# A change to a kernel

A Trainium2 kernel in Tile for eight cores. Each change is traced through the code before it is run; then its result is given, and at the end why.

## The inputs

From the reference program:

~~~python
kernel_name = 'mk_adaln_d1_jaxref_r8_755656'
~~~

The reference program's inputs, by name, type and shape, before any split over the cores:

~~~text
L0_attn_x: bfloat16 [4, 1024, 128]
L0_attn_gamma1: bfloat16 [128]
L0_attn_beta1: bfloat16 [128]
L0_attn_wq: bfloat16 [128, 16, 8]
L0_attn_wk: bfloat16 [128, 16, 8]
L0_attn_wv: bfloat16 [128, 16, 8]
L0_attn_wo: bfloat16 [16, 8, 128]
L0_attn_w1: bfloat16 [128, 512]
L0_attn_b1: bfloat16 [512]
L0_attn_w2: bfloat16 [512, 128]
L0_attn_b2: bfloat16 [128]
L0_ffn_norm_scale: bfloat16 [128]
L0_ffn_w_router: bfloat16 [8, 128]
L0_ffn_w_up: bfloat16 [8, 704, 128]
L0_ffn_w_down: bfloat16 [8, 128, 352]
L0_c: bfloat16 [4, 128]
L0_wmod: bfloat16 [128, 768]
~~~

## The kernel

This version passes the check below.

~~~python
import concourse.bass as bass
import concourse.tile as tile
from concourse import mybir
from concourse.kernels.custom_comms.operand import get_peer_info
from concourse.libnrt import PhysicalAddress, logical_to_physical_core_id
from concourse.replica_groups import get_hbm_peer
F32 = mybir.dt.float32
I32 = mybir.dt.int32
BF = mybir.dt.bfloat16
ACT = mybir.ActivationFunctionType
ALU = mybir.AluOpType
ET = mybir.EngineType
GROUP = [list(range(8))]
AXY = ("core_a", "core_b", "hbm")
def input_shard_spec():
    return {
        "L0_attn_x": (("core_a", "core_b"), "hbm", None),
        "L0_c": (("core_a", "core_b"), None),
        "L0_ffn_w_up": (AXY, None, None),
        "L0_ffn_w_down": (AXY, None, None),
    }
def kernel(tc, ins, outs):
    nc = tc.nc
    out = outs[0]
    E, H, F, NE = 128, 352, 512, 8
    HM, HT = 256, H - 256
    DN = 5 * E
    WM, WW = DN + 2 * HM, DN + 2 * H
    from contextlib import ExitStack
    with ExitStack() as ctx:
        const = ctx.enter_context(tc.tile_pool(name="const", bufs=1))
        work = ctx.enter_context(tc.tile_pool(name="work", bufs=1))
        rot = ctx.enter_context(tc.tile_pool(name="rot", bufs=4))
        sp = ctx.enter_context(tc.tile_pool(name="sp", bufs=16))
        atp = ctx.enter_context(tc.tile_pool(name="atp", bufs=5))
        pf = ctx.enter_context(tc.tile_pool(name="pf", bufs=2, space=bass.MemoryType.PSUM))
        pg = ctx.enter_context(tc.tile_pool(name="pg", bufs=2, space=bass.MemoryType.PSUM))
        pv = ctx.enter_context(tc.tile_pool(name="pv", bufs=2, space=bass.MemoryType.PSUM))
        py = ctx.enter_context(tc.tile_pool(name="py", bufs=2, space=bass.MemoryType.PSUM))
        kvr = work.tile([128, 144], BF, name="kvr")
        wall = const.tile([128, NE, WM], BF, name="wall")
        wtail = const.tile([128, 2, NE, HT], BF, name="wtail")
        gath = [work.tile([128, 8, 2 * E], BF, name=f"gath{k}") for k in range(2)]
        cc = ctx.enter_context(tc.collective(
            replica_groups=GROUP, shared_outs=[kvr[:], wall[:], wtail[:], gath[0][:], gath[1][:]], sems=4))
        ctx.enter_context(tc.manual_schedule(engines={ET.PE, ET.Activation, ET.DVE, ET.Pool}))
        xt = const.tile([128, 4, E], BF, name="xt")
        nc.sync.dma_start(out=xt[:], in_=ins["L0_attn_x"][0].rearrange("(p j) e -> p j e", p=128))
        ccol = const.tile([128, 1], BF, name="ccol")
        nc.scalar.dma_start(out=ccol[:], in_=ins["L0_c"][:, :].rearrange("o e -> e o"))
        nc.scalar.preload_act_table(ACT.Gelu)
        wmod = const.tile([128, 768], BF, name="wmod")
        nc.sync.dma_start(out=wmod[:], in_=ins["L0_wmod"][:, :])
        vecs = const.tile([128, 7], BF, name="vecs")
        nc.sync.dma_start(out=vecs[:, 0:1], in_=ins["L0_attn_gamma1"][:].unsqueeze(1))
        nc.sync.dma_start(out=vecs[:, 1:2], in_=ins["L0_attn_beta1"][:].unsqueeze(1))
        nc.sync.dma_start(out=vecs[:, 2:3], in_=ins["L0_ffn_norm_scale"][:].unsqueeze(1))
        nu = const.tile([128, 2, 2, 128], BF, name="nu")
        nr = const.tile([96, 2, 128], BF, name="nr")
        upv = ins["L0_ffn_w_up"][0].rearrange("(k h) d -> h k d", k=2)
        nc.sync.dma_start(out=nu[:], in_=upv[0:256].rearrange("(p s) k d -> p k s d", s=2))
        nc.sync.dma_start(out=nr[:], in_=upv[256:352])
        wdn = const.tile([128, H], BF, name="wdn")
        nc.sync.dma_start(out=wdn[:], in_=ins["L0_ffn_w_down"][0])
        wdt = const.tile([128, 4, HT], BF, name="wdt")
        nc.sync.dma_start(out=wdt[:], in_=ins["L0_ffn_w_down"][0][:, HM:H].unsqueeze(1).broadcast_to([128, 4, HT]))
        wqkv = const.tile([128, 3, 128], BF, name="wqkv")
        nc.sync.dma_start(out=wqkv[:, 0, :], in_=ins["L0_attn_wk"][:, :, :].rearrange("e h d -> e (h d)"))
        nc.sync.dma_start(out=wqkv[:, 1, :], in_=ins["L0_attn_wv"][:, :, :].rearrange("e h d -> e (h d)"))
        nc.sync.dma_start(out=wqkv[:, 2, :], in_=ins["L0_attn_wq"][:, :, :].rearrange("e h d -> e (h d)"))
        wo = const.tile([128, E], BF, name="wo")
        nc.sync.dma_start(out=wo[:], in_=ins["L0_attn_wo"][:, :, :].rearrange("h d e -> (h d) e"))
        w1 = const.tile([128, F], BF, name="w1")
        nc.sync.dma_start(out=w1[:], in_=ins["L0_attn_w1"][:, :])
        nc.sync.dma_start(out=vecs[:, 3:7], in_=ins["L0_attn_b1"][:].rearrange("(k p) -> p k", p=128))
        w2 = const.tile([128, 4, E], BF, name="w2")
        nc.sync.dma_start(out=w2[:], in_=ins["L0_attn_w2"][:, :].rearrange("(k p) e -> p k e", p=128))
        b2 = const.tile([1, E], BF, name="b2")
        nc.sync.dma_start(out=b2[:], in_=ins["L0_attn_b2"][:].unsqueeze(0))
        wr = const.tile([8, 128], BF, name="wr")
        nc.sync.dma_start(out=wr[:], in_=ins["L0_ffn_w_router"][:, :])
        V, P, A, T = nc.vector, nc.gpsimd, nc.scalar, nc.tensor
        def identity(t):
            P.memset(t[:], 0.0)
            P.affine_select(out=t[:], in_=t[:], compare_op=ALU.not_equal, fill=1.0, base=0,
                            pattern=[[-1, 128]], channel_multiplier=1)
        def rsqrt(src, eps, n, name, scale=None):
            r = work.tile([128, n], F32, name=name)
            if scale is None:
                P.tensor_scalar(r[:], src, eps, None, ALU.add)
            else:
                P.tensor_scalar(r[:], src, scale, eps, ALU.mult, ALU.add)
            P.tensor_tensor(r[:], r[:], nhalf[:, 0:n], ALU.pow)
            return r
        def bn(src):
            st = rot.tile([128, 6], F32, name="bst")
            V.bn_stats(st[:], src)
            return st
        def tiles(g2):
            return (2 * g2, 2 * g2 + 1)
        def sl(g2):
            return slice(2 * g2, 2 * g2 + 2)
        def stats2(src, mv, g2):
            sts = [bn(src[:, j, :]) for j in tiles(g2)]
            for st, j in zip(sts, tiles(g2)):
                V.bn_aggr(mv[:, j, :], st[:])
        nhalf = const.tile([128, 4], F32, name="nhalf")
        P.memset(nhalf[:], -0.5)
        idb = const.tile([128, 128], BF, name="idb")
        identity(idb)
        vx = work.tile([128, 4, 129], BF, name="vx")
        P.memset(vx[:, :, 128:129], 1.0)
        ones = const.tile([1, 128], BF, name="ones")
        P.memset(ones[:], 1.0)
        two = const.tile([1, 128], BF, name="two")
        P.memset(two[:], 2.0)
        wown = const.tile([128, WW], BF, name="wown")
        bmask = const.tile([128, 128], F32, name="bmask")
        bm3 = bmask[:].rearrange("p (h d) -> p h d", d=8)
        sil = const.tile([128, 1], F32, name="sil")
        A.activation(sil[:], ccol[:], ACT.Tanh, scale=0.5)
        u = const.tile([128, 1], F32, name="u")
        uh = const.tile([128, 1], BF, name="uh")
        ul = const.tile([128, 1], BF, name="ul")
        mva = work.tile([128, 4, 2], F32, name="mva")
        mvb = work.tile([128, 4, 2], F32, name="mvb")
        st0, st1 = bn(xt[:, 0, :]), bn(xt[:, 1, :])
        V.bn_aggr(mva[:, 0, :], st0[:])
        V.scalar_tensor_tensor(u[:], sil[:], 1.0, ccol[:], ALU.add, ALU.mult)
        V.bn_aggr(mva[:, 1, :], st1[:])
        V.tensor_copy(uh[:], u[:])
        st2 = bn(xt[:, 2, :])
        V.tensor_tensor(ul[:], u[:], uh[:], ALU.subtract)
        st3 = bn(xt[:, 3, :])
        V.bn_aggr(mva[:, 2, :], st2[:])
        V.bn_aggr(mva[:, 3, :], st3[:])
        ras = [rsqrt(mva[:, sl(g2), 1], 4e-5, 2, f"ra{g2}", scale=4.0) for g2 in range(2)]
        P.memset(bmask[:], 1.0)
        P.affine_select(out=bm3, in_=bm3, compare_op=ALU.is_ge, fill=0.0, base=0,
                        pattern=[[-8, 16], [0, 8]], channel_multiplier=1)
        P.affine_select(out=bm3, in_=bm3, compare_op=ALU.is_ge, fill=0.0, base=7,
                        pattern=[[8, 16], [0, 8]], channel_multiplier=-1)
        uhb, ulb = uh[:].broadcast_to([128, 128]), ul[:].broadcast_to([128, 128])
        mod = const.tile([128, 6, 128], F32, name="mod")
        amul = const.tile([128, 2, 128], F32, name="amul")
        pm0 = pf.tile([128, 2, 128], F32, tag="f", name="pm0")
        pm0a = pv.tile([128, 128], F32, tag="m", name="pm0a")
        T.matmul(pm0a[:], ones[:], two[:], start=True, stop=False)
        T.matmul(pm0a[:], uhb, wmod[:, 128:256], start=False, stop=False)
        T.matmul(pm0a[:], ulb, wmod[:, 128:256], start=False, stop=True)
        T.matmul(pm0[:, 0, :], uhb, wmod[:, 0:128], start=True, stop=False)
        T.matmul(pm0[:, 0, :], ulb, wmod[:, 0:128], start=False, stop=True)
        A.activation(mod[:, 0, :], pm0[:, 0, :], ACT.Copy, scale=0.5)
        pm1 = pf.tile([128, 4, 128], F32, tag="f", name="pm1")
        T.matmul(pm1[:], uhb, wmod[:, 256:768], start=True, stop=False)
        T.matmul(pm1[:], ulb, wmod[:, 256:768], start=False, stop=True)
        A.activation(mod[:, 2:6, :], pm1[:], ACT.Copy, scale=0.5)
        sa, sb = mod[:, 0, :], mod[:, 3, :]
        vecf = const.tile([128, 7], F32, name="vecf")
        V.tensor_copy(vecf[:, 0:3], vecs[:, 0:3])
        gam, bet, nsc = vecf[:, 0:1], vecf[:, 1:2], vecf[:, 2:3]
        nsE = const.tile([128, 1], F32, name="nsE")
        V.tensor_scalar(nsE[:], nsc, E ** 0.5, None, ALU.mult)
        pw = pg.tile([128, 2 * H], BF, tag="m", name="pw")
        for k in range(2):
            for s in range(2):
                T.transpose(pw[:, (1 - k) * HM + 128 * s:(1 - k) * HM + 128 * s + 128], nu[:, k, s, :], idb[:])
            T.transpose(pw[:, 2 * HM + (1 - k) * HT:2 * HM + (2 - k) * HT], nr[:, k, :], idb[0:96, 0:96])
        A.activation(wown[:, DN:WW], pw[:], ACT.Copy, scale=nsE[:])
        pw2 = pv.tile([128, 5, 128], BF, tag="m", name="pw2")
        wdtf = wdt[:].rearrange("p a b -> p (a b)")
        for s in range(2):
            T.transpose(pw2[:, s, :], wdn[:, s:256:2], idb[:])
        for r in range(3):
            T.transpose(pw2[:, 2 + r, :], wdtf[:, 128 * r:128 * r + 128], idb[:])
        A.activation(wown[:, 0:DN], pw2[:].rearrange("p a b -> p (a b)"), ACT.Copy)
        h = work.tile([128, 4, E], F32, name="h")
        hn = work.tile([128, 4, E], BF, name="hn")
        l1T = work.tile([128, 4, 128], BF, name="l1T")
        kp = work.tile([128, 4, 128], BF, name="kp")
        def center(g2):
            ts = []
            for j in tiles(g2):
                t = rot.tile([128, E], F32, name="t1")
                V.scalar_tensor_tensor(t[:], xt[:, j, :], mva[:, j, 0:1], pm0a[:], ALU.subtract, ALU.mult)
                ts.append(t)
            return ts
        def make_h(g2, ts):
            for i, j in enumerate(tiles(g2)):
                V.scalar_tensor_tensor(h[:, j, :], ts[i][:], ras[g2][:, i:i + 1], sa, ALU.mult, ALU.add)
        t0 = center(0)
        make_h(0, t0)
        t1 = center(1)
        stats2(h, mvb, 0)
        make_h(1, t1)
        stats2(h, mvb, 1)
        rbs = [rsqrt(mvb[:, sl(g2), 1], 1e-6, 2, f"rb{g2}") for g2 in range(2)]
        pkvs = py.tile([128, 129], F32, tag="y", name="pkvs")
        def norm(dst, src, mv, r, g2):
            for i, j in enumerate(tiles(g2)):
                V.tensor_scalar(dst[:, j, :], src[:, j, :], mv[:, j, 0:1], r[:, i:i + 1], ALU.subtract, ALU.mult)
        def flip(dst, src, g2):
            pt = pf.tile([128, 2, 128], BF, tag="f", name="pt")
            for i, j in enumerate(tiles(g2)):
                T.transpose(pt[:, i, :], src[:, j, :], idb[:])
            V.tensor_scalar(dst[:, sl(g2), :], pt[:], gam, bet, ALU.mult, ALU.add)
        def kv(g2):
            pk = pv.tile([128, 2, 128], F32, tag="m", name="pk")
            pvv = pg.tile([128, 2, 128], F32, tag="m", name="pvv")
            for i, j in enumerate(tiles(g2)):
                T.matmul(pk[:, i, :], l1T[:, j, :], wqkv[:, 0, :], start=True, stop=True)
                T.matmul(pvv[:, i, :], l1T[:, j, :], wqkv[:, 1, :], start=True, stop=True)
            return pk, pvv
        def kv_out(g2, pkv):
            V.tensor_scalar(kp[:, sl(g2), :], pkv[0][:], 0.0, 0.001, ALU.max, ALU.add)
            A.activation(vx[:, sl(g2), 0:128], pkv[1][:], ACT.Copy)
        norm(hn, h, mvb, rbs[0], 0)
        flip(l1T, hn, 0)
        norm(hn, h, mvb, rbs[1], 1)
        pk0 = kv(0)
        kv_out(0, pk0)
        flip(l1T, hn, 1)
        pk1 = kv(1)
        for j in range(2):
            T.matmul(pkvs[:], kp[:, j, :], vx[:, j, :], start=(j == 0), stop=False)
        kv_out(1, pk1)
        for j in range(2, 4):
            T.matmul(pkvs[:], kp[:, j, :], vx[:, j, :], start=False, stop=(j == 3))
        kvm = work.tile([128, 144], BF, name="kvm")
        V.tensor_scalar(kvm[:, 128:144], bmask[:, 0:128:8], pkvs[:, 128:129], None, ALU.mult)
        V.tensor_tensor(kvm[:, 0:128], pkvs[:, 0:128], bmask[:], ALU.mult)
        for arm in tc.SwitchCoreId([ET.Pool], n=128):
            peer = get_hbm_peer(arm.pa)
            cc.remote_dma(kvr[:], kvm[:], remote_sem=cc.sems[0], pid=peer.peer_pid,
                          routing_id=peer.peer_routing_id, dma_engine_mask=peer.peer_dma_mask)
        cc.wait_inc(cc.sems[0], 16, acquire=[kvr[:]])
        winc = cc.remote_dma_broadcast_einops(wall[:], wown[:, 0:WM], remote_sem=cc.sems[1], repeat="R p f -> S p R f")
        winc += cc.remote_dma_broadcast_einops(wtail[:], wown[:, WM:WW].rearrange("p (k f) -> p k f", k=2),
                                               remote_sem=cc.sems[1], repeat="R p k f -> S p k R f")
        cc.wait_inc(cc.sems[1], winc, acquire=[wall[:], wtail[:]])
        P.memset(wall[0:32, 3:8:4, 4 * E:5 * E], 0.0)
        idf = const.tile([128, 128], F32, name="idf")
        identity(idf)
        qp = work.tile([128, 512], BF, name="qp")
        pns = [pf.tile([128, 2, 144], F32, tag="f", name="pn") for _ in range(2)]
        for g2 in range(2):
            pq = pg.tile([128, 256], F32, tag="m", name="pq")
            T.matmul(pq[:], wqkv[:, 2, :], l1T[:, sl(g2), :], start=True, stop=True)
            V.tensor_scalar(qp[:, 256 * g2:256 * g2 + 256], pq[:], 0.0, 0.001, ALU.max, ALU.add)
        for g2 in range(2):
            for k, w in enumerate((kvm, kvr)):
                for i, j in enumerate(tiles(g2)):
                    T.matmul(pns[g2][:, i, :], qp[:, 128 * j:128 * j + 128], w[:], start=(k == 0 and i == 0), stop=(k == 1),
                             skip_group_check=True)
        gmul = const.tile([128, 2, 128], F32, name="gmul")
        sgn = const.tile([128, 2, 128], F32, name="sgn")
        gv = mod[:, 2:6:3, :]
        V.tensor_scalar(sgn[:], gv, 0.0, 2.0, ALU.is_ge, ALU.mult)
        V.tensor_copy(vecf[:, 3:7], vecs[:, 3:7])
        V.tensor_scalar(sgn[:], sgn[:], -1.0, None, ALU.add)
        add1 = work.tile([128, 4, E], F32, name="add1")
        xa = work.tile([128, 4, E], F32, name="xa")
        mvc = work.tile([128, 4, 2], F32, name="mvc")
        mvd = work.tile([128, 4, 2], F32, name="mvd")
        att = work.tile([128, 4, 128], BF, name="att")
        attT = work.tile([128, 4, 128], BF, name="attT")
        an = work.tile([128, 4, E], BF, name="an")
        l2T = work.tile([128, 4, 128], BF, name="l2T")
        gT = work.tile([128, 4, 512], BF, name="gT")
        x2 = work.tile([128, 4, E], F32, name="x2")
        h2x = work.tile([128, 4, E + 2], F32, name="h2x")
        h2 = h2x[:, :, 0:E]
        P.memset(h2x[:, :, E:E + 1], (1e-6 * E) ** 0.5)
        xnT = work.tile([128, 512], BF, name="xnT")
        base = work.tile([128, 4, E], F32, name="base")
        HV = (0, 1)
        for g2 in HV:
            rden = rot.tile([128, 2, 16], F32, name="rden")
            V.reciprocal(rden[:], pns[g2][:, :, 128:144])
            V.tensor_tensor(
                att[:, sl(g2), :].rearrange("p a (h d) -> p a h d", d=8),
                pns[g2][:, :, 0:128].rearrange("p a (h d) -> p a h d", d=8),
                rden[:].unsqueeze(3).broadcast_to([128, 2, 16, 8]), ALU.mult)
        V.tensor_tensor(gmul[:], gv, sgn[:], ALU.mult)
        V.tensor_scalar(amul[:, 1, :], mod[:, 4, :], 1.0, None, ALU.add)
        gab, gbb = gmul[:, 0:1, :], gmul[:, 1:2, :]
        def keep_warm(n):
            dum = py.tile([128, 512], F32, tag="y", name="dum")
            for _ in range(n):
                T.matmul(dum[:], idb[:], w1[:], start=True, stop=True)
        def att_flip(g2):
            pat = pg.tile([128, 2, 128], BF, tag="m", name="pat")
            for i, j in enumerate(tiles(g2)):
                T.transpose(pat[:, i, :], att[:, j, :], idb[:])
            A.activation(attT[:, sl(g2), :], pat[:], ACT.Copy)
        def proj(g2):
            pa = pv.tile([128, 2, E], F32, tag="m", name="pa")
            for i, j in enumerate(tiles(g2)):
                T.matmul(pa[:, i, :], attT[:, j, :], wo[:], start=True, stop=True)
            return pa
        def add_on(g2, pa):
            V.tensor_tensor(add1[:, sl(g2), :], pa[:], h[:, sl(g2), :], ALU.add)
            stats2(add1, mvc, g2)
            return rsqrt(mvc[:, sl(g2), 1], 1e-6, 2, f"rc{g2}")
        att_flip(0)
        pa0 = proj(0)
        att_flip(1)
        pa1 = proj(1)
        rcs = [add_on(0, pa0)]
        V.scalar_tensor_tensor(gmul[:], gmul[:], 0.25, sgn[:], ALU.max, ALU.mult)
        rcs.append(add_on(1, pa1))
        keep_warm(4)
        for g2 in HV:
            P.tensor_tensor(xa[:, sl(g2), :], add1[:, sl(g2), :], gab.broadcast_to([128, 2, 128]), ALU.mult)
            P.tensor_tensor(xa[:, sl(g2), :], xa[:, sl(g2), :], xt[:, sl(g2), :], ALU.add)
        def up(g2, k):
            ph = (pg if k % 2 else pv).tile([128, 256], F32, tag="m", name="ph")
            T.matmul(ph[:], w1[:, 128 * k:128 * k + 128], l2T[:, sl(g2), :], start=True, stop=True)
            A.activation(gT[:, k, 256 * g2:256 * g2 + 256], ph[:], ACT.Gelu, bias=vecf[:, 3 + k:4 + k])
        def dn_bias():
            po = pf.tile([128, 2, E], F32, tag="f", name="po")
            for i in range(2):
                T.matmul(po[:, i, :], ones[:], b2[:], start=(i == 0), stop=False, skip_group_check=True)
            return po
        def dn(g2, k, po):
            for i, j in enumerate(tiles(g2)):
                T.matmul(po[:, i, :], gT[:, k, 128 * j:128 * j + 128], w2[:, k, :], start=False, stop=(k == 3),
                         skip_group_check=True)
        o2s = [work.tile([128, 2, E], F32, name=f"o2{g2}") for g2 in HV]
        norm(an, add1, mvc, rcs[0], 0)
        flip(l2T, an, 0)
        norm(an, add1, mvc, rcs[1], 1)
        for k in range(4):
            up(0, k)
        flip(l2T, an, 1)
        pwr = py.tile([128, 8], BF, tag="y", name="pwr")
        T.transpose(pwr[:], wr[:], idb[0:8, 0:8])
        wrT = const.tile([128, 8], F32, name="wrT")
        V.tensor_scalar(wrT[:], pwr[:], nsc, None, ALU.mult)
        po0 = dn_bias()
        for k in range(4):
            dn(0, k, po0)
            if k == 2:
                up(1, 0)
        A.activation(o2s[0][:], po0[:], ACT.Gelu)
        for k in range(1, 4):
            up(1, k)
        po1 = dn_bias()
        for k in range(4):
            dn(1, k, po1)
        keep_warm(6)
        A.activation(o2s[1][:], po1[:], ACT.Gelu)
        warm = const.tile([1, 1], F32, name="warm")
        A.activation(warm[:], o2s[1][0:1, 0, 0:1], ACT.Silu)
        def make_x2(g2):
            o2 = o2s[g2]
            V.tensor_tensor(o2[:], o2[:], gab.broadcast_to([128, 2, 128]), ALU.mult)
            V.tensor_tensor(x2[:, sl(g2), :], o2[:], xa[:, sl(g2), :], ALU.add)
            stats2(x2, mvd, g2)
        def center2(g2):
            ts = []
            for j in tiles(g2):
                t = rot.tile([128, E], F32, name="t2")
                V.scalar_tensor_tensor(t[:], x2[:, j, :], mvd[:, j, 0:1], amul[:, 1, :], ALU.subtract, ALU.mult)
                ts.append(t)
            return ts
        def make_h2(g2, rd, ts):
            for i, j in enumerate(tiles(g2)):
                V.scalar_tensor_tensor(h2[:, j, :], ts[i][:], rd[:, i:i + 1], sb, ALU.mult, ALU.add)
        def square(g2):
            ms = work.tile([128, 2], F32, name=f"ms{g2}")
            for i, j in enumerate(tiles(g2)):
                junk = rot.tile([128, E + 1], F32, name="junk")
                if i:
                    V.scalar_tensor_tensor(junk[:], h2x[:, j, 0:E + 1], 1.0, h2x[:, j, 0:E + 1], ALU.mult, ALU.mult,
                                           accum_out=ms[:, i:i + 1])
                else:
                    A.activation(junk[:], h2x[:, j, 0:E + 1], ACT.Square, accum_out=ms[:, i:i + 1])
            return ms
        def flip_h2(g2):
            pt3 = pf.tile([128, 256], F32, tag="f", name="pt3")
            for i, j in enumerate(tiles(g2)):
                T.transpose(pt3[:, 128 * i:128 * i + 128], h2[:, j, :], idf[:])
            return pt3
        r2all = work.tile([128, 4], F32, name="r2all")
        def rms_inv(ms, name):
            r = r2all[:, sl(name)]
            P.tensor_tensor(r, ms[:], nhalf[:, 0:2], ALU.pow)
            return r
        def copy_h2T(g2, pt3):
            h2T = work.tile([128, 256], F32, name=f"h2T{g2}")
            A.activation(h2T[:], pt3[:], ACT.Copy)
            return h2T
        psc = py.tile([128, 4, 8], F32, tag="y", name="psc")
        def raw_scores(g2, h2T):
            for i in range(2):
                T.matmul(psc[:, 2 * g2 + i, :], h2T[:, 128 * i:128 * i + 128], wrT[:], start=True, stop=True)
        def make_xn(g2, r2):
            xn = rot.tile([128, 2, E], BF, name="xn")
            V.tensor_tensor(xn[:], h2[:, sl(g2), :], r2.unsqueeze(2).broadcast_to([128, 2, E]), ALU.mult)
            return xn
        def make_xnT(g2, xn):
            px = pf.tile([128, 256], BF, tag="f", name="px")
            for i in range(2):
                T.transpose(px[:, 128 * i:128 * i + 128], xn[:, i, :], idb[:])
            A.activation(xnT[:, 256 * g2:256 * g2 + 256], px[:], ACT.Copy)
        cw = work.tile([128, 4, 8], F32, name="cw")
        def router():
            mx = work.tile([128, 4, 8], F32, name="mx")
            for i in range(4):
                V.max(mx[:, i, :], psc[:, i, :])
            ex = work.tile([128, 4, 8], F32, name="ex")
            V.tensor_tensor(ex[:], psc[:], mx[:, :, 0:1].broadcast_to([128, 4, 8]), ALU.subtract)
            mk = work.tile([128, 4, 8], F32, name="mk")
            V.tensor_tensor(mk[:], psc[:], mx[:, :, 1:2].broadcast_to([128, 4, 8]), ALU.is_ge)
            yield
            V.tensor_tensor(ex[:], ex[:], r2all[:].unsqueeze(2).broadcast_to([128, 4, 8]), ALU.mult)
            th = work.tile([128, 4, 8], F32, name="th")
            A.activation(th[:], ex[:], ACT.Tanh, scale=-0.5 * E ** 0.5)
            yield
            V.tensor_scalar(ex[:], th[:], 1.0, None, ALU.add)
            yield
            V.reciprocal(ex[:], ex[:])
            yield
            sm = work.tile([128, 4], F32, name="sm")
            V.reduce_sum(sm[:], ex[:], axis=mybir.AxisListType.X)
            V.scalar_tensor_tensor(ex[:], ex[:], -0.5, mk[:], ALU.add, ALU.mult)
            yield
            V.tensor_scalar(sm[:], sm[:], -4.0, None, ALU.add)
            yield
            V.reciprocal(sm[:], sm[:])
            yield
            V.tensor_tensor(cw[:], ex[:], sm[:].unsqueeze(2).broadcast_to([128, 4, 8]), ALU.mult)
        chunks = []
        for e in (0, 4):
            for d in range(2):
                chunks += [(e + d, 0), (e + d, 1)]
            chunks += [(None, 3 * e // 4), (None, 3 * e // 4 + 1)]
            for d in range(2, 4):
                chunks += [(e + d, 0), (e + d, 1)]
            chunks.append((None, 3 * e // 4 + 2))
        units = [chunks[i:i + 2] for i in range(0, 22, 2)]
        NU = len(units)
        def pieces(ch):
            e, s = ch
            if e is not None:
                return [(e, 0, 128, s)]
            e, r = 4 * (s // 3), s % 3
            return [[(e, 0, 96, 2), (e + 1, 96, 128, 2)], [(e + 1, 0, 64, 3), (e + 2, 64, 128, 3)],
                    [(e + 2, 0, 32, 4), (e + 3, 0, 128, 4)]][r]
        def weights(k, ch):
            e, s = ch
            if e is not None:
                return wall[:, e, DN + k * HM + 128 * s:DN + k * HM + 128 * s + 128]
            return wtail[:, k].rearrange("p r f -> p (r f)")[:, 128 * s:128 * s + 128]
        last = {}
        for u in range(NU):
            for i, ch in enumerate(units[u]):
                for q, pc in enumerate(pieces(ch)):
                    last[pc[0]] = last[pc[0] // 2 + 100] = (u, i, q)
        sils = {}
        def gate(hf, u):
            g = pg.tile([128, 2, 256], F32, tag="m", name="g")
            for i, ch in enumerate(units[u]):
                T.matmul(g[:, i, :], weights(0, ch), xnT[:, 256 * hf:256 * hf + 256], start=True, stop=True)
            sils[hf, u] = sp.tile([128, 2, 256], BF, name="s")
            A.activation(sils[hf, u][:], g[:], ACT.Silu)
        by_act = {(0, 5), (0, 8), (1, 0), (1, 3), (1, 6)}
        drain_act = {(0, 1), (0, 3), (1, 1), (1, 2)}
        dng = const.tile([128, 4, DN], BF, name="dng")
        def scale_down(e):
            P.tensor_tensor(dng[:, e - 4, :].rearrange("p (s d) -> p s d", d=128),
                            wall[:, e, 0:DN].rearrange("p (s d) -> p s d", d=128),
                            gbb.broadcast_to([128, 5, 128]), ALU.mult)
        class Half:
            def __init__(self, hf):
                self.hf = hf
                self.at = {}
                self.y = {}
                self.acc = work.tile([128, 2, E], F32, name=f"acc{hf}")
            def val(self, u):
                pool, tag = (pf, "f") if (self.hf or u >= 5) and u % 2 else (pv, "m")
                v = pool.tile([128, 2, 256], F32, tag=tag, name="v")
                for i, ch in enumerate(units[u]):
                    T.matmul(v[:, i, :], weights(1, ch), xnT[:, 256 * self.hf:256 * self.hf + 256],
                             start=True, stop=True)
                at = atp.tile([128, 2, 256], BF, name="at")
                src = v
                if (self.hf, u) in by_act:
                    src = atp.tile([128, 2, 256], BF, name="vb")
                    A.activation(src[:], v[:], ACT.Copy)
                V.tensor_tensor(at[:], src[:], sils[self.hf, u][:], ALU.mult)
                self.at[u] = at
            def down(self, u):
                done = []
                for i, ch in enumerate(units[u]):
                    for q, (e, p0, p1, blk) in enumerate(pieces(ch)):
                        b = e // 2
                        new = b not in self.y
                        if new:
                            self.y[b] = py.tile([128, 2, 2, E], F32, tag="y", name="y")
                        w = dng[p0:p1, e - 4, 128 * blk:128 * blk + 128] if self.hf and e >= 4 else \
                            wall[p0:p1, e, 128 * blk:128 * blk + 128]
                        for t in range(2):
                            T.matmul(self.y[b][:, e % 2, t, :], self.at[u][p0:p1, i, 128 * t:128 * t + 128], w,
                                     start=(new and t == 0), stop=(last[e] == (u, i, q)), skip_group_check=True)
                        if last[b + 100] == (u, i, q):
                            done.append(b)
                return done
            def drain(self, b):
                hf, y, acc = self.hf, self.y[b], self.acc
                cws = cw[:, sl(hf), :]
                if b < 3 or not hf:
                    pr = rot.tile([128, 2, 2, E], F32, name="pr")
                    if (hf, b) in drain_act:
                        for i in range(2):
                            for t in range(2):
                                A.activation(pr[:, i, t, :], y[:, i, t, :], ACT.Copy,
                                             scale=cws[:, t, 2 * b + i:2 * b + i + 1])
                    else:
                        cwv = cws[:, :, 2 * b:2 * b + 2].rearrange("p t e -> p e t")
                        V.tensor_tensor(pr[:], y[:], cwv.unsqueeze(3).broadcast_to([128, 2, 2, E]), ALU.mult)
                    if b == 0:
                        P.tensor_tensor(acc[:], pr[:, 0], pr[:, 1], ALU.add)
                    else:
                        for i in range(2):
                            P.tensor_tensor(acc[:], acc[:], pr[:, i], ALU.add)
                if hf and b == 1:
                    P.tensor_tensor(acc[:], acc[:], gbb.broadcast_to([128, 2, 128]), ALU.mult)
                    P.tensor_tensor(acc[:], acc[:], base[:, sl(hf), :], ALU.add)
                if b == 3:
                    ob = work.tile([128, 2, E], BF, name=f"ob{hf}")
                    if hf:
                        t3 = rot.tile([128, 2, E], F32, name="t3")
                        for t in range(2):
                            V.scalar_tensor_tensor(t3[:, t, :], y[:, 0, t, :], cws[:, t, 6:7], acc[:, t, :],
                                                   ALU.mult, ALU.add)
                        for t in range(2):
                            V.scalar_tensor_tensor(ob[:, t, :], y[:, 1, t, :], cws[:, t, 7:8], t3[:, t, :],
                                                   ALU.mult, ALU.add)
                    else:
                        P.tensor_tensor(acc[:], acc[:], gbb.broadcast_to([128, 2, 128]), ALU.mult)
                        P.tensor_tensor(ob[:], acc[:], base[:, sl(hf), :], ALU.add)
                    ship(hf, ob)
        def ship(k, ob):
            ov = out[:, :, :].rearrange("b (s p j) e -> p (b s) j e", s=2, j=4)[:, :, 2 * k:2 * k + 2, :]
            gk = gath[k][:].rearrange("p r (j e) -> p r j e", j=2)
            for arm in tc.SwitchCoreId([ET.Pool, ET.SP], n=128):
                me = arm.logical % 8
                first = arm.logical - me
                def phys(r):
                    return PhysicalAddress.from_phys(logical_to_physical_core_id(first + r, 0))
                if me:
                    peer = get_peer_info(arm.pa, phys(0))
                    cc.remote_dma(gath[k][:, me, :], ob[:].rearrange("p j e -> p (j e)"), remote_sem=cc.sems[2 + k],
                                  pid=peer.peer_pid, routing_id=peer.peer_routing_id,
                                  dma_engine_mask=peer.peer_dma_mask)
                else:
                    inc = sum(bin(get_peer_info(phys(r), arm.pa).peer_dma_mask).count("1") for r in range(1, 8))
                    nc.sync.dma_start(out=ov[:, 0:1], in_=ob[:].unsqueeze(1))
                    cc.wait_inc(cc.sems[2 + k], inc, acquire=[gath[k][:, 1:8, :]])
                    nc.sync.dma_start(out=ov[:, 1:8], in_=gk[:, 1:8])
        def mk_base(g2):
            P.tensor_tensor(base[:, sl(g2), :], h2[:, sl(g2), :], gbb.broadcast_to([128, 2, 128]), ALU.mult)
            P.tensor_tensor(base[:, sl(g2), :], base[:, sl(g2), :], x2[:, sl(g2), :], ALU.add)
        def x2_a(g2):
            o2 = o2s[g2]
            og = rot.tile([128, 2, E], F32, name="og")
            V.tensor_tensor(og[:], o2[:], gab.broadcast_to([128, 2, 128]), ALU.mult)
            V.tensor_tensor(x2[:, sl(g2), :], og[:], xa[:, sl(g2), :], ALU.add)
        x2_a(0)
        stats2(x2, mvd, 0)
        rd0 = rsqrt(mvd[:, sl(0), 1], 1e-5, 2, "rd0")
        t0 = center2(0)
        x2_a(1)
        make_h2(0, rd0, t0)
        ms0 = square(0)
        p30 = flip_h2(0)
        stats2(x2, mvd, 1)
        r20 = rms_inv(ms0, 0)
        rd1 = rsqrt(mvd[:, sl(1), 1], 1e-5, 2, "rd1")
        h2T0 = copy_h2T(0, p30)
        keep_warm(2)
        raw_scores(0, h2T0)
        keep_warm(1)
        t1 = center2(1)
        xn0 = make_xn(0, r20)
        make_xnT(0, xn0)
        keep_warm(2)
        halves = [Half(0), Half(1)]
        gate(0, 0)
        gate(0, 1)
        make_h2(1, rd1, t1)
        halves[0].val(0)
        ms1 = square(1)
        p31 = flip_h2(1)
        gate(0, 2)
        halves[0].val(1)
        r21 = rms_inv(ms1, 1)
        h2T1 = copy_h2T(1, p31)
        xn1 = make_xn(1, r21)
        gate(0, 3)
        halves[0].val(2)
        raw_scores(1, h2T1)
        make_xnT(1, xn1)
        mk_base(0)
        mk_base(1)
        for e in range(4, 8):
            scale_down(e)
        rt = router()
        ng = 4
        downs, drains = [0, 1, 2], []
        for n in range(3, 2 * NU):
            while ng < min(2 * NU, n + 3):
                gate(ng // NU, ng % NU)
                ng += 1
            next(rt, 0)
            next(rt, 0)
            halves[n // NU].val(n % NU)
            downs.append(n)
            while drains:
                u, b = drains.pop(0)
                halves[u].drain(b)
            while len(downs) > 3:
                m = downs.pop(0)
                drains += [(m // NU, b) for b in halves[m // NU].down(m % NU)]
        while downs:
            for u, b in drains:
                halves[u].drain(b)
            m = downs.pop(0)
            drains = [(m // NU, b) for b in halves[m // NU].down(m % NU)]
        halves[1].drain(3)
~~~

## The check

Each version is built for the chip and then run in the instruction-level simulator with its race detector on. The run must end, and the outputs must be finite and agree with the reference within bounds. A version can fail by a data race, a semaphore race, a deadlock, NaN or inf, wrong values, a read of memory that it has not written, or a refusal by the build. The simulator fills memory that was never written with NaN and refuses most reads of bytes that still belong to an earlier tile. Tile gives a tile its slot at its first write; tiles of one tag take their slots in the order in which the code first writes them, while other ready work may be reordered; a deadlock over slots is found when the kernel is built.

## Change 1, to the kernel above

~~~diff
--- before.py
+++ after.py
@@ -238,7 +238,6 @@
         winc += cc.remote_dma_broadcast_einops(wtail[:], wown[:, WM:WW].rearrange("p (k f) -> p k f", k=2),
                                                remote_sem=cc.sems[1], repeat="R p k f -> S p k R f")
         cc.wait_inc(cc.sems[1], winc, acquire=[wall[:], wtail[:]])
-        P.memset(wall[0:32, 3:8:4, 4 * E:5 * E], 0.0)
         idf = const.tile([128, 128], F32, name="idf")
         identity(idf)
         qp = work.tile([128, 512], BF, name="qp")
@@ -313,6 +312,9 @@
         for g2 in HV:
             P.tensor_tensor(xa[:, sl(g2), :], add1[:, sl(g2), :], gab.broadcast_to([128, 2, 128]), ALU.mult)
             P.tensor_tensor(xa[:, sl(g2), :], xa[:, sl(g2), :], xt[:, sl(g2), :], ALU.add)
+        for e, r, p0, p1 in ((0, 0, 96, 128), (1, 0, 0, 96), (1, 1, 64, 128), (2, 1, 0, 64), (2, 2, 32, 64),
+                             (2, 2, 64, 128), (3, 2, 0, 32)):
+            P.memset(wall[p0:p1, e:8:4, (2 + r) * E:(3 + r) * E], 0.0)
         def up(g2, k):
             ph = (pg if k % 2 else pv).tile([128, 256], F32, tag="m", name="ph")
             T.matmul(ph[:], w1[:, 128 * k:128 * k + 128], l2T[:, sl(g2), :], start=True, stop=True)
@@ -444,10 +446,9 @@
         def pieces(ch):
             e, s = ch
             if e is not None:
-                return [(e, 0, 128, s)]
+                return [(e, s)]
             e, r = 4 * (s // 3), s % 3
-            return [[(e, 0, 96, 2), (e + 1, 96, 128, 2)], [(e + 1, 0, 64, 3), (e + 2, 64, 128, 3)],
-                    [(e + 2, 0, 32, 4), (e + 3, 0, 128, 4)]][r]
+            return [(e + r, 2 + r), (e + r + 1, 2 + r)]
         def weights(k, ch):
             e, s = ch
             if e is not None:
@@ -465,13 +466,18 @@
                 T.matmul(g[:, i, :], weights(0, ch), xnT[:, 256 * hf:256 * hf + 256], start=True, stop=True)
             sils[hf, u] = sp.tile([128, 2, 256], BF, name="s")
             A.activation(sils[hf, u][:], g[:], ACT.Silu)
-        by_act = {(0, 5), (0, 8), (1, 0), (1, 3), (1, 6)}
-        drain_act = {(0, 1), (0, 3), (1, 1), (1, 2)}
-        dng = const.tile([128, 4, DN], BF, name="dng")
-        def scale_down(e):
-            P.tensor_tensor(dng[:, e - 4, :].rearrange("p (s d) -> p s d", d=128),
-                            wall[:, e, 0:DN].rearrange("p (s d) -> p s d", d=128),
-                            gbb.broadcast_to([128, 5, 128]), ALU.mult)
+        by_act = {(0, 5), (0, 8), (1, 3), (1, 6)}
+        drain_act = {(0, 0), (0, 1), (0, 3), (1, 1)}
+        dng = const.tile([128, 6, DN], BF, name="dng")
+        def scale_down(eng, e, g):
+            lo, n, step = [(0, 3, 0), (0, 4, 0), (0, 2, 3), (0, 2, 3)][e % 4]
+            def view(t):
+                v = t.rearrange("p (s d) -> p s d", d=128)
+                if step:
+                    return bass.AP(v.tensor, v.offset, [v.ap[0], [step * 128, 2], [128, 2], [1, 128]])
+                return v[:, 0:n, :]
+            bc = g.unsqueeze(1).broadcast_to([128, 2, 2, 128]) if step else g.broadcast_to([128, n, 128])
+            eng.tensor_tensor(view(dng[:, e - 2, :]), view(wall[:, e, 0:DN]), bc, ALU.mult)
         class Half:
             def __init__(self, hf):
                 self.hf = hf
@@ -479,7 +485,7 @@
                 self.y = {}
                 self.acc = work.tile([128, 2, E], F32, name=f"acc{hf}")
             def val(self, u):
-                pool, tag = (pf, "f") if (self.hf or u >= 5) and u % 2 else (pv, "m")
+                pool, tag = (pf, "f") if not self.hf and u == 2 or (self.hf or u >= 6) and u % 2 else (pv, "m")
                 v = pool.tile([128, 2, 256], F32, tag=tag, name="v")
                 for i, ch in enumerate(units[u]):
                     T.matmul(v[:, i, :], weights(1, ch), xnT[:, 256 * self.hf:256 * self.hf + 256],
@@ -494,15 +500,15 @@
             def down(self, u):
                 done = []
                 for i, ch in enumerate(units[u]):
-                    for q, (e, p0, p1, blk) in enumerate(pieces(ch)):
+                    for q, (e, blk) in enumerate(pieces(ch)):
                         b = e // 2
                         new = b not in self.y
                         if new:
                             self.y[b] = py.tile([128, 2, 2, E], F32, tag="y", name="y")
-                        w = dng[p0:p1, e - 4, 128 * blk:128 * blk + 128] if self.hf and e >= 4 else \
-                            wall[p0:p1, e, 128 * blk:128 * blk + 128]
+                        src = dng[:, e - 2] if self.hf and e >= 2 else wall[:, e]
+                        w = src[:, 128 * blk:128 * blk + 128]
                         for t in range(2):
-                            T.matmul(self.y[b][:, e % 2, t, :], self.at[u][p0:p1, i, 128 * t:128 * t + 128], w,
+                            T.matmul(self.y[b][:, e % 2, t, :], self.at[u][:, i, 128 * t:128 * t + 128], w,
                                      start=(new and t == 0), stop=(last[e] == (u, i, q)), skip_group_check=True)
                         if last[b + 100] == (u, i, q):
                             done.append(b)
@@ -510,7 +516,7 @@
             def drain(self, b):
                 hf, y, acc = self.hf, self.y[b], self.acc
                 cws = cw[:, sl(hf), :]
-                if b < 3 or not hf:
+                if b < 2 or not hf:
                     pr = rot.tile([128, 2, 2, E], F32, name="pr")
                     if (hf, b) in drain_act:
                         for i in range(2):
@@ -522,26 +528,26 @@
                         V.tensor_tensor(pr[:], y[:], cwv.unsqueeze(3).broadcast_to([128, 2, 2, E]), ALU.mult)
                     if b == 0:
                         P.tensor_tensor(acc[:], pr[:, 0], pr[:, 1], ALU.add)
+                        if hf:
+                            P.tensor_tensor(acc[:], acc[:], gbb.broadcast_to([128, 2, 128]), ALU.mult)
+                            P.tensor_tensor(acc[:], acc[:], base[:, sl(hf), :], ALU.add)
                     else:
                         for i in range(2):
                             P.tensor_tensor(acc[:], acc[:], pr[:, i], ALU.add)
-                if hf and b == 1:
-                    P.tensor_tensor(acc[:], acc[:], gbb.broadcast_to([128, 2, 128]), ALU.mult)
-                    P.tensor_tensor(acc[:], acc[:], base[:, sl(hf), :], ALU.add)
+                dst = acc
                 if b == 3:
-                    ob = work.tile([128, 2, E], BF, name=f"ob{hf}")
-                    if hf:
-                        t3 = rot.tile([128, 2, E], F32, name="t3")
+                    dst = work.tile([128, 2, E], BF, name=f"ob{hf}")
+                if hf and b > 1:
+                    t3 = rot.tile([128, 2, E], F32, name="t3")
+                    for src, to, i in ((acc, t3, 0), (t3, dst, 1)):
                         for t in range(2):
-                            V.scalar_tensor_tensor(t3[:, t, :], y[:, 0, t, :], cws[:, t, 6:7], acc[:, t, :],
-                                                   ALU.mult, ALU.add)
-                        for t in range(2):
-                            V.scalar_tensor_tensor(ob[:, t, :], y[:, 1, t, :], cws[:, t, 7:8], t3[:, t, :],
-                                                   ALU.mult, ALU.add)
-                    else:
+                            V.scalar_tensor_tensor(to[:, t, :], y[:, i, t, :], cws[:, t, 2 * b + i:2 * b + i + 1],
+                                                   src[:, t, :], ALU.mult, ALU.add)
+                if b == 3:
+                    if not hf:
                         P.tensor_tensor(acc[:], acc[:], gbb.broadcast_to([128, 2, 128]), ALU.mult)
-                        P.tensor_tensor(ob[:], acc[:], base[:, sl(hf), :], ALU.add)
-                    ship(hf, ob)
+                        P.tensor_tensor(dst[:], acc[:], base[:, sl(hf), :], ALU.add)
+                    ship(hf, dst)
         def ship(k, ob):
             ov = out[:, :, :].rearrange("b (s p j) e -> p (b s) j e", s=2, j=4)[:, :, 2 * k:2 * k + 2, :]
             gk = gath[k][:].rearrange("p r (j e) -> p r j e", j=2)
@@ -588,25 +594,24 @@
         make_xnT(0, xn0)
         keep_warm(2)
         halves = [Half(0), Half(1)]
+        gmb = const.tile([128, 1, 128], BF, name="gmb")
         gate(0, 0)
         gate(0, 1)
         make_h2(1, rd1, t1)
         halves[0].val(0)
+        V.tensor_copy(gmb[:], gbb)
+        scale_down(P, 5, gbb)
+        scale_down(V, 2, gmb[:])
         ms1 = square(1)
+        halves[0].val(1)
         p31 = flip_h2(1)
         gate(0, 2)
-        halves[0].val(1)
+        halves[0].val(2)
         r21 = rms_inv(ms1, 1)
         h2T1 = copy_h2T(1, p31)
-        xn1 = make_xn(1, r21)
         gate(0, 3)
-        halves[0].val(2)
-        raw_scores(1, h2T1)
-        make_xnT(1, xn1)
+        scale_down(P, 6, gbb)
         mk_base(0)
-        mk_base(1)
-        for e in range(4, 8):
-            scale_down(e)
         rt = router()
         ng = 4
         downs, drains = [0, 1, 2], []
@@ -614,11 +619,21 @@
             while ng < min(2 * NU, n + 3):
                 gate(ng // NU, ng % NU)
                 ng += 1
-            next(rt, 0)
-            next(rt, 0)
+            if n == 3:
+                raw_scores(1, h2T1)
+                xn1 = make_xn(1, r21)
+                mk_base(1)
+                scale_down(P, 7, gbb)
+            if n == 5:
+                make_xnT(1, xn1)
+            if n in (8, 9):
+                scale_down(V, n - 5, gmb[:])
+            if n > 3:
+                next(rt, 0)
+                next(rt, 0)
             halves[n // NU].val(n % NU)
             downs.append(n)
-            while drains:
+            while drains and n > 7:
                 u, b = drains.pop(0)
                 halves[u].drain(b)
             while len(downs) > 3:
~~~

### Trace

1. Hunks in order.
 - The single `P.memset(wall[0:32, 3:8:4, ...])` goes. Seven Pool memsets on `wall` sub-blocks come after the `xa` loop.
 - `pieces` returns `(e, blk)` pairs without partition bounds.
 - `by_act` and `drain_act` change. `dng` grows from 4 to 6 experts. `scale_down(eng, e, g)` uses a hand-built `bass.AP`.
 - `val` picks pf for (0,2) and pv for (0,5).
 - `down` uses all 128 partitions, with `dng[:, e - 2]` for half 1 and e >= 2.
 - `drain` moves the `gbb`/`base` step to b == 0 and handles b = 2 of half 1 by `scalar_tensor_tensor`.
 - In the tail, `gmb` is new. `scale_down` calls are spread over Pool and DVE; `raw_scores(1)`, `make_xn(1)`, `mk_base(1)` move to n = 3 and `make_xnT(1)` to n = 5. Router steps start at n = 4 and drains at n = 8.

2. Do the memsets zero exactly the rows that the old bounds skipped? Block 2+r holds flattened tail rows 128r..128r+127 of four 96-row copies.
 - Old r=0: expert 0 rows 0:96, expert 1 rows 96:128. The zeros are (0,0,96,128) and (1,0,0,96).
 - Old r=1: expert 1 rows 0:64, expert 2 rows 64:128. The zeros are (1,1,64,128) and (2,1,0,64).
 - Old r=2: expert 2 rows 0:32, expert 3 rows 0:128 with 0:32 zeroed. The zeros are (2,2,32,64), (2,2,64,128) and (3,2,0,32).

 The slice `e:8:4` covers e and e+4. The column `(2 + r) * E` equals block 2+r. Every foreign row meets a zero weight, and `at` is finite. The complement is exact.

3. Are the partition ranges plausible for the engine? The starts are 0, 32, 64 and 96, and the range from 32 is cut at 64. The Trainium skill does not state a length limit per start. The cut keeps each range from 32 inside one quadrant, and none runs past 128.

4. Does any read of `wall` precede the memsets? The memsets follow `cc.wait_inc(cc.sems[1], winc, acquire=[wall[:], wtail[:]])`. The first readers are `gate(0, 0)` and `scale_down(P, 5, gbb)`, both far below. DVE now also reads `wall`, through `scale_down(V, 2, gmb[:])`. It is an ordinary read after the acquire and after the memsets in code order, so the dependency tracking covers it. Peers' writes all precede the wait, so none lands over a zero.

5. `pieces` gives (e+r, 2+r) and (e+r+1, 2+r): r=1 gives (1,3), (2,3) and r=2 gives (2,4), (3,4). That agrees with the old list. `last` still keys on `pc[0]`. Bank b=0 closes in unit 2, at chunk (None,1), q=0. Bank b=1 opens there with expert 2, t=0 and start=True. `y` is 2·2·128 fp32 = 2048 bytes, one bank. Only its first matmul has start, so later groups in disjoint columns find clear bits and overwrite, as the Trainium skill's page on PSUM allows.

6. Does `scale_down` cover every block that is read? Needed blocks are e%4=0: 0,1,2; 1: 0..3; 2: 0,1,3,4; 3: 0,1,4. The views give 3 blocks, 4 blocks, then steps 384 and 128, i.e. 0,1,3,4 for both last cases. The highest element is 3·128+128+127 = 639, inside 640. The broadcast is `g.unsqueeze(1).broadcast_to([128, 2, 2, 128])` from [128,1,128], which fits. Three free dims match the `att` multiply on DVE. For Pool the Trainium skill names no lower limit. The built AP keeps `v.ap[0]` for partitions, and its later dims stay within the row. It keeps `v.tensor` and `v.offset`, so tracking by tensor has what it needs; the constructor itself is not printed.

7. Is each `dng` expert written before it is read? The calls are P 5, V 2, P 6, P 7 (n=3), V 3 (n=8), V 4 (n=9): 2..7 complete, indices 0..5. Half 1's first `down` is unit 11 at n=14. Expert 2 of half 1 is first read in unit 13, n=16. All are written earlier. `gmb` is written by `V.tensor_copy(gmb[:], gbb)` before V 2. Rounding the gate to bf16 adds about 2^-9 relative on three experts of one half, comparable to the bf16 weights' own rounding. Inputs all start at partition 0, so the DVE quadrant hang does not arise.

8. Router against drains. The generator has 7 yields, so 8 `next` calls. n = 4..7 give 8, and `cw` is written at n=7. `raw_scores(1)` is at n=3 and the `r21` write comes earlier, so both halves of `psc` and `r2all` exist at n=4. `while drains and n > 7` first drains (0,0) at n=8. `cw` exists by then.

9. Does the delayed drain deadlock the two `y` slots? `psc` holds one slot.
 - n=3: `down(0)` writes y[0] in the other, free since the last `dum`.
 - n=4: the DVE reads of `psc` are issued.
 - n=5: `down(2)` opens y[1], in psc's slot.
 - n=8: (0,0) is drained by ScalarE, then `down(5)` finishes y[1] and opens y[2] in y[0]'s slot.
 - n=9: y[1] is drained.
 - n=11: `down(8)` finishes y[2] and opens y[3].
 - n=12 drains y[2]; n=13 finishes y[3]; n=14 drains it, and `down(11)` opens half 1's y[0].

 Each release is issued before its taker, so no cycle forms.

10. pf slots: p30, px0, p31, v(0,2), px1, v(0,7), v(0,9). p30 and px0 were read by ScalarE before v(0,2). p31 is read by `copy_h2T(1, p31)` before px1 at n=5. pv slots: v0, v1, v3, v4, v5, v6 rotate, each freed by its DVE multiply. `at` has at most four live of 5. For (0,2), `gate(0, 2)` precedes `val(2)`, so `sils` exists.

11. `xnT` half 1: `make_xnT(1, xn1)` is at n=5. `gate(1, 0)` is ng=11, issued once n+3 > 11, at n=9. The order closes it. Gates 4 and 5 at n=3 read only half 0.

12. Drain arithmetic, half 1: b=0 gives acc = (pr0+pr1)·gbb + base. b=1 adds pr of experts 2,3, now scaled in `dng`. b=2: acc → t3 → acc with columns 4,5. b=3: acc → t3 → ob with columns 6,7. Half 0 keeps unscaled `wall`, multiplies once at b=3 and adds base. `mk_base(0)` and `mk_base(1)` precede both uses. Each op takes only `y` from PSUM; acc and t3 are in SBUF. `t3` has 4 buffers for two uses. Drains come in order 0,1,2,3.

13. Engine cycle check around `square(1)`: DVE runs make_h2(1), val 0, the gmb copy, scale 2, square, val 1. PE runs v1 before p31. v1 needs no DVE op behind it, and p31 needs only make_h2(1). ScalarE's square needs make_h2(1). No cycle. Space grows 2560 + 256 bytes, which is small. `ship` and its semaphores are untouched, and each half still ships once, from Pool's or DVE's last write.

14. No fault was found. The riskiest new accesses are the `bass.AP` views in `scale_down`, closed by their bound of 639 < 640, and the first read of `cw`, closed by `n > 7`. What remains is how the builder takes the hand-built pattern and the bf16 gate's tolerance. The forecast is a pass.

Verdict before the run: it passes the check (chance of passing: 86 in 100).

### Result

The version passed the check.

## Why change 1 passed

A near version read memory that it had not written, or went out of bounds:

~~~text
concourse.bass_interp.WorkerFailure: Worker process crashed during simulation: 1 (exit code 1), 2 (exit code 1), 3 (exit code 1), 4 (exit code 1), 5 (exit code 1), 6 (exit code 1), 7 (exit code 1)
Worker 1 raised RuntimeError: Attempt to read data for sbuf tensor cw_624 (id: 93) accessed memory that's uninitialized
(The other workers' errors are in this exception's `raised`, and on stderr.)
~~~

From that version to this one:

~~~diff
--- before.py
+++ after.py
@@ -634,5 +634,5 @@
             halves[n // NU].val(n % NU)
             downs.append(n)
-            while drains:
+            while drains and n > 7:
                 u, b = drains.pop(0)
                 halves[u].drain(b)
~~~

The easiest place to break is the first read of `cw`. `router()` has seven `yield`s, and the write `V.tensor_tensor(cw[:], ex[:], sm[:]...)` stands after the last, so it is emitted on the eighth `next`. With `if n > 3:` and two `next(rt, 0)` per trip, n=4, 5, 6 and 7 supply calls 2, 4, 6 and 8.

Meanwhile `down(2)` at n=5 completes bank b=0 of half 0 and queues (0, 0). With the near version's `while drains:`, trip n=6 drains it after six router calls. `drain` then reads `cws` as the `scale` of a ScalarE activation, since `drain_act` now holds (0, 0), and no earlier instruction has written `cw`.

The message names `cw` as uninitialized. The message gives only the tensor, but in the code only `drain` reads `cw`, through `cws`, and the first drain traced is (0, 0). `while drains and n > 7` holds the first drain to n=8, after the write. Before this change the router started at n=3, so its eighth call fell at n=6, ahead of that trip's drain.

The rule comes from the code and the message: dependencies follow traced accesses, so a write traced after the read cannot feed it.

The later drain does not starve the PSUM slots: at n=8 (0, 0) drains before `down(5)` opens y[2].

The trace in hindsight. Step 8 decided it: seven yields, eight calls over n=4 to 7, first drain at n=8. Step 9 then checked that the delay leaves a slot for y[2]. Step 10 is false in one detail: v5 is not freed by its DVE multiply, because (0, 5) is in `by_act` and the ScalarE copy into `vb` is what reads it out of PSUM. The slot is still freed, so its conclusion stands. The near version's message confirms that the `n > 7` guard is what protects `cw`. The pass settles, for the build and the simulator, the hand-built `bass.AP` left open in steps 6 and 14, the memset partition ranges of step 3, and the bf16 gate's tolerance in step 7. It says nothing about the chip (not run).

To carry over. When a generator's steps are started later in an unrolled loop, count the `next` calls up to the one that writes its result and compare that trip with the first trip that reads it. If the reader is delayed to match, recheck that the PSUM slot it frees is still released before the next tile takes it.
